# A change to a kernel

A Trainium2 kernel in raw Bass. Each change is traced through the code before it is run; then its result is given, and at the end why.

## The inputs

From the reference program:

~~~python
kernel_name = 'mk_vit_tower_postln_d1_tok_img1024_r4_8a078d'
~~~

The reference program's inputs, by name, type and shape:

~~~text
x: float32 [16, 3, 96, 96]
L0_tok_W: float32 [768, 256]
L0_attn_ln1_g: float32 [256]
L0_attn_ln1_b: float32 [256]
L0_attn_Wqkv: float32 [256, 768]
L0_attn_bqkv: float32 [768]
L0_attn_Wo: float32 [256, 256]
L0_attn_bo: float32 [256]
L0_attn_ln2_g: float32 [256]
L0_attn_ln2_b: float32 [256]
L0_attn_W1: float32 [256, 1024]
L0_attn_b1: float32 [1024]
L0_attn_W2: float32 [1024, 256]
L0_attn_b2: float32 [256]
L0_ffn_W1: float32 [8, 256, 1024]
L0_ffn_b1: float32 [8, 1024]
L0_ffn_W2: float32 [8, 1024, 256]
L0_ffn_b2: float32 [8, 256]
L0_ffn_Wr: float32 [256, 8]
L0_ffn_br: float32 [8]
~~~

## The kernel

This version passes the check below. Parts that the changes do not touch are left out, as marked.

~~~python
from contextlib import ExitStack
import numpy as np
import concourse.bass as bass
from concourse.bass import ds
from concourse import mybir
ALU = mybir.AluOpType
ACT = mybir.ActivationFunctionType
F32 = mybir.dt.float32
BF16 = mybir.dt.bfloat16
I32 = mybir.dt.int32
AX = mybir.AxisListType.X
P = 128
IMGS, SEQ, D, H, HD = 16, 36, 256, 16, 16
TOK = IMGS * SEQ
KT = D // P
TILES = [(t, min(P, TOK - t)) for t in range(0, TOK, P)]
NT = len(TILES)
PATCH_K = 3 * 16 * 16 // P
F = 1024
FT = F // P
E = 8
PAIRS = IMGS // 2
EARLY_IMGS = 2 * P // SEQ // 2 * 2
HG = 2
HP = H // HG
PW = 2 * SEQ
VW = HG * HD
PARTS = ((0, 2 * P), (2 * P, TOK))
LATE = NT - 2
SL = 32
PER = 2
CAP = PER * SL
GP = P // SL
FG = F // GP
FIXED = E * PER
SPARE = max(k + (TOK - k * CAP - k) // SL for k in range(1, E + 1) if TOK >= k * (CAP + 1))
RF = FIXED // GP
RD = -(-SPARE // GP)
NR = RF + RD
FIRST = 0
ASKED = [r for r in range(1, RF)] + [FIRST] + [r for r in range(RF, NR)]
BW = F + D
FAR = 4096.0
EXP_W = KT * F + FT * D
ROW_W = D + 2
EPS = 1e-5
NEG = -1e30
def const_layout():
    at, out = 0, {}
    for name, w in (("ident", P), ("headmask", 4), ("cos", NT * HD), ("sin", NT * HD), ("before", P), ("ones", P),
                    ("vmask", D), ("causal", 8 * SEQ), ("id64", 64), ("tokno", NT), ("tokid", 2 * NT), ("thr", E * GP * RD),
                    ("earlier", E * E), ("spareno", GP * RD * E), ("slotno", P), ("eidx", E), ("home", E),
                    ("away", E), ("roundno", RD), ("owner", FIXED), ("part", 1)):
        out[name] = (at, at + w)
        at += w
    return out, at
def shape_constants():
# ... lines 58 to 60 left out
    def put(name, a):
        lo, hi = lay[name]
        c[:, lo:hi] = np.broadcast_to(a, (P,) + a.shape[1:]).reshape(P, hi - lo)
    put("ident", np.eye(P))
    put("headmask", ((p[:, None] % 64) // HD == np.arange(4)[None, :]).astype(np.float32))
    inv = 1.0 / 10000.0 ** (np.arange(0, HD, 2, dtype=np.float32) / np.float32(HD))
    pos = ((p[:, None] + P * np.arange(NT)[None, :]) % SEQ).astype(np.float32)
    ang = pos[:, :, None] * np.concatenate([inv, inv]).astype(np.float32)[None, None, :]
    sign = np.where(np.arange(HD) < HD // 2, -1.0, 1.0)
    put("cos", np.cos(ang))
# ... lines 71 to 77 left out
    put("causal", np.tile(ca, (1, 8)))
    put("id64", (q[:, None] == np.arange(64)[None, :]).astype(np.float32))
    put("tokno", p[:, None] + P * np.arange(NT)[None, :] + 1.0)
    put("thr", np.tile(CAP + SL * np.arange(GP * RD), E)[None, :])
# ... lines 82 to 86 left out
    put("home", CAP * np.arange(E)[None, :])
    put("away", RF * P - CAP - CAP * np.arange(E)[None, :])
    put("roundno", GP * np.arange(RD)[None, :])
    put("owner", (np.arange(FIXED) // PER)[None, :])
    put("part", np.where((p // SL != 1) & (p % SL < E), p % SL, -1)[:, None])
    return c
def tower(nc, xT_d, tokw_d, wqkv_d, wo_d, w1_d, w2_d, we_d, wr_d, rows_d, cols_d, eb_d, const_d, out_d):
    ctx = ExitStack()
    with ctx:
        def sb(name, shape, dt=F32):
            return ctx.enter_context(nc.sbuf_tensor(name, shape, dt))
        def sem(name):
            return ctx.enter_context(nc.semaphore(name))
        lay, cw = const_layout()
        const = sb("const", [P, cw])
        def cst(name):
            return const[:, lay[name][0]:lay[name][1]]
        ident = cst("ident")
        tok_dram = nc.dram_tensor("token_rows", [TOK + 1, ROW_W], F32, kind="Internal").ap()
        v_dram = nc.dram_tensor("v_scratch", [TOK, D], F32, kind="Internal").ap()
        RES = 2
# ... lines 108 to 110 left out
        def carve(n):
            at[0] += n
            assert at[0] <= (E - RES) * EXP_W
            return early[:, at[0] - n:at[0]]
# ... lines 115 to 129 left out
        biasb = sb("biasb", [P, BW], BF16)
        mine = sb("mine", [P, NR * P], BF16)
        rows = sb("rows", [P, 5 * D + E])
        cols = sb("cols", [P, 4 * KT + FT])
# ... lines 134 to 136 left out
        x2 = carve(NT * D).rearrange("p (i c) -> p i c", i=NT)
        nT = sb("nT", [P, KT, TOK])
        oT = nT
        bst = sb("bst", [P, NT, 6])
        mv = sb("mv", [P, NT, 2])
        nw = sb("nw", [P, 4, NT])
        scr = sb("scr", [P, 6336 + 576 + 16])
        nrm = [x2, pay, pay]
        qk = scr[:, 0:1024].rearrange("p (b n) -> p b n", b=2)
        ropec = scr[:, 1024:2048].rearrange("p (b n) -> p b n", b=2)
        ropes = scr[:, 2048:3072].rearrange("p (b n) -> p b n", b=2)
        bias = scr[:, 1024:1024 + BW]
        vt = mid
        QTW = TOK + 32
        qT = scr[:, 3584:3584 + KT * QTW].rearrange("p (t n) -> p t n", t=KT)
        pT = scr[:, 4800:4800 + 2 * HP * PW].rearrange("p (b g n) -> p b g n", b=2, g=HP)
        hidT = scr[:, 2304:2304 + FT * TOK].rearrange("p (k n) -> p k n", k=FT)
        xeT = scr[:, 1280:1280 + 2 * KT * P].rearrange("p (b k n) -> p b k n", b=2, k=KT)
        eh = scr[:, 1792:1792 + GP * FG].rearrange("p (s n) -> p s n", s=GP)
        ehT = scr[:, 2816:2816 + 2 * GP * FG].rearrange("p (b s n) -> p b s n", b=2, s=GP)
        xr = scr[:, 4864:4864 + NR * ROW_W].rearrange("p (r c) -> p r c", r=NR)
        perm = scr[:, 0:NT * P].rearrange("p (i n) -> p i n", i=NT)
        permb = scr[:, NT * P:2 * NT * P].bitcast(BF16).rearrange("p (b i n) -> p b i n", b=2, i=NT)
        ez = [res[:, b, :] for b in (0, 2)]
        eout = [res[:, b, :] for b in (1, 3, 4)]
        blank = sb("blank", [1, ROW_W])
        est = sb("est", [P, 2, 16])
        eti = sb("eti", [P, 3], I32)
        lg = sb("lg", [P, NT, E])
        lmax = sb("lmax", [P, NT])
        first = sb("first", [P, NT, E])
        gate = sb("gate", [P, NT])
        onehot = sb("onehot", [P, NT, E])
        onehotb = sb("onehotb", [P, NT, E], BF16)
        beforeb = sb("beforeb", [P, P], BF16)
# ... lines 172 to 180 left out
        more = sb("more", [P, RD + 1])
        row = sb("row", [P, NT])
        pos = sb("pos", [P, NT])
        tokb = sb("tokb", [P, NT, 2], BF16)
        tidi = sb("tidi", [P, NR], I32)
        mx = sb("mx", [P, 2, H])
        rinv = sb("rinv", [P, 2, KT * PW])
        caus = sb("caus", [P, 8 * SEQ], BF16)
        id64 = sb("id64b", [P, 64], BF16)
        score = [ctx.enter_context(nc.psum_tensor(f"bank{b}{b + 1}", [P, 1024], F32)) for b in (0, 2)]
        bank = [score[b // 2][:, (b % 2) * 512:(b % 2 + 1) * 512] for b in range(4)]
        bank45 = ctx.enter_context(nc.psum_tensor("bank45", [P, 1024], F32))
        bank += [bank45[:, 0:512], bank45[:, 512:1024]]
        bank67 = ctx.enter_context(nc.psum_tensor("bank67", [P, 1024], F32))
# ... lines 195 to 252 left out
        permb_ready = sem("permb_ready")
        tid_mm = sem("tid_mm")
        tid_ready = sem("tid_ready")
        pay_ready = sem("pay_ready")
        meta_ready = sem("meta_ready")
        xr_in = [sem(f"xr_in{r}") for r in range(NR)]
        perm_ready = sem("perm_ready")
        mine_ready = sem("mine_ready")
        slot_ready = sem("slot_ready")
        gather_mm = sem("gather_mm")
        gather_ready = sem("gather_ready")
        turn_mm = sem("turn_mm")
        turn_ready = sem("turn_ready")
# ... lines 266 to 275 left out
        def inverse_root(eng, link, vh, y, a, b, var, fused=True):
# ... lines 277 to 279 left out
            for _ in range(3):
                if fused and y.shape[1] == 1:
                    link(eng.scalar_tensor_tensor(out=b, in0=y, scalar=y, in1=vh, op0=ALU.mult, op1=ALU.mult))
                else:
                    link(eng.tensor_tensor(a, y, y, ALU.mult))
                    link(eng.tensor_tensor(b, a, vh, ALU.mult))
                if fused:
                    link(eng.scalar_tensor_tensor(out=y, in0=b, scalar=1.5, in1=y, op0=ALU.add, op1=ALU.mult))
                else:
                    link(eng.tensor_scalar(b, b, 1.5, None, ALU.add))
                    link(eng.tensor_tensor(y, b, y, ALU.mult))
        def rounds_in_use(eng):
            eng.wait_ge(meta_ready, 2)
            return eng.value_load(metai[0:1, GP * RD:GP * RD + 1], min_val=RF, max_val=NR)
        def w1_of(e, g, k):
            at = e * EXP_W + (g * KT + k) * FG
            return we[:, at:at + FG]
        def w2_of(e, j):
            at = e * EXP_W + KT * F + j * D
            return we[:, at:at + D]
        def place(r, s):
            return s // PER + GP // PER * r if r < RF else (r - RF) % 2 * GP + s
        @block.sync
        def _(sp):
# ... lines 304 to 316 left out
            for i, (t0, n) in enumerate(TILES):
                sp.wait_ge(vt_ready, i + 1)
                sp.dma_start(v_dram[t0:t0 + n, :], vt[0:n, i, :]).then_inc(vt_out[i], 16)
                if i in (2, NT - 1):
                    part = 0 if i == 2 else 1
                    lo, hi = (0, EARLY_IMGS) if part == 0 else (EARLY_IMGS, IMGS)
                    for t in range(2) if part == 0 else range(2, NT):
                        sp.wait_ge(vt_out[t], 16)
                    for j in range(HG):
                        sp.dma_start(vrep[SEQ * j:SEQ * (j + 1), lo:hi, :],
                                     v_dram.rearrange("(i k) c -> k i c", k=SEQ)[:, lo:hi, :])\
                            .then_inc(vrep_in[part], 16)
            sp.wait_ge(bias_clear, 1)
# ... lines 330 to 342 left out
            sp.dma_start(tok_dram[1 + whole * P:, :], pay[0:TOK - whole * P, whole, :]).then_inc(rows_out, 16)
            n_rounds = rounds_in_use(sp)
            def owner(k):
                return sp.value_load(metai[0:1, k:k + 1], min_val=0, max_val=E - 1)
            def spare_up(k, e):
                at = k % (2 * GP) * EXP_W
                sp.dma_start(we[:, at:at + KT * F], we_d[ds(e, 1), :, 0:KT * F].rearrange("o p c -> (o p) c"))\
                    .then_inc(spare_w1[k % (2 * GP)], 16)
            def spare_down(k, e):
                at = k % (2 * GP) * EXP_W + KT * F
                sp.dma_start(we[:, at:at + FT * D], we_d[ds(e, 1), :, KT * F:EXP_W].rearrange("o p c -> (o p) c"))\
                    .then_inc(spare_w2[k % (2 * GP)], 16)
# ... lines 355 to 380 left out
            for k in (6, 7):
                spare_down(k, o67[k - 6])
            for r in range(RF + 2, NR):
                with sp.If(n_rounds > r):
                    for k in range(GP * (r - RF), GP * (r - RF + 1)):
                        e = owner(k)
                        if k % GP == 0:
# ... lines 388 to 393 left out
        def _(pe):
            def transpose_tile(l, i):
                t0, n = TILES[i]
                b = bank[(1 if l == 2 else 5) + i % 2]
                pe.wait_ge(nrm_ready[l], i + 1)
                if i >= 2:
                    pe.wait_ge(nT_ready[l], i - 1)
                for k in range(KT):
                    last = pe.transpose(b[:, k * P:k * P + n], nrm[l][0:n, i, k * P:(k + 1) * P], ident[0:n, 0:n])
                last.then_inc(nT_mm[l], 1)
            def embed(i, k):
                t0, n = TILES[i]
                last = pe.matmul(bank[i][0:n, 0:D], xT[:, k, t0:t0 + n], tokw[:, k, :],
                                 start=(k == 0), stop=(k == PATCH_K - 1))
                if k == PATCH_K - 1:
                    last.then_inc(tok_mm, 1)
# ... lines 410 to 421 left out
            def project_qk(i):
# ... lines 423 to 431 left out
                for k in range(KT):
                    last = pe.matmul(bank[2 * (i % 2)][0:n, :], nT[:, k, t0:t0 + n], wqkv[:, k, 0:2 * D],
                                     start=(k == 0), stop=(k == KT - 1))
                last.then_inc(qk_mm, 1)
            def project_v(i):
                t0, n = TILES[i]
                dst = bank[6 if i == NT - 1 else 2 * (i % 2) + 1]
                for k in range(KT):
                    last = pe.matmul(dst[0:n, 0:D], nT[:, k, t0:t0 + n], wqkv[:, k, 2 * D:3 * D],
                                     start=(k == 0), stop=(k == KT - 1))
                last.then_inc(v_mm, 1)
            def turn_qk(i):
                t0, n = TILES[i]
                pe.wait_ge(rope_ready, i + 1)
                if i == 0:
                    pe.wait_ge(res_ready, NT)
                else:
                    pe.wait_ge(qT_ready, i)
                    pe.wait_ge(km_ready, i)
                for j, dst in enumerate((bank[4][:, 0:P], bank[4][:, P:2 * P], bank[7][:, 0:P], bank[4][:, 2 * P:3 * P])):
                    last = pe.transpose(dst[:, 0:n], ropec[0:n, i % 2, j * P:(j + 1) * P], ident[0:n, 0:n])
                last.then_inc(qkT_mm, 1)
            transpose_tile(0, 1)
# ... lines 455 to 489 left out
            def turn_probs(p):
                pe.wait_ge(prob_ready, p + 1)
                if p >= 1:
                    pe.wait_ge(pT_ready, p)
                else:
                    pe.wait_ge(nT_ready[0], NT)
                    pe.wait_ge(qT_ready, NT)
                    pe.wait_ge(km_ready, NT)
                for g in range(HP):
                    last = pe.transpose(bank45[0:HG * SEQ, g * P:(g + 1) * P],
                                        prob[:, p % 2, g * HG * SEQ:(g + 1) * HG * SEQ], ident)
                last.then_inc(pT_mm, 1)
# ... lines 502 to 521 left out
            def out_proj(i):
                t0, n = TILES[i]
                if i == 0:
                    pe.wait_ge(mlp_in, 64)
                    pe.wait_ge(dif_ready, PAIRS)
                if i == 3:
                    pe.wait_ge(pT_ready, PAIRS)
                pe.wait_ge(oT_ready, -(-(t0 + n) // (2 * SEQ)))
                for k in range(KT):
                    last = pe.matmul(bank[i][0:n, 0:D], oT[:, k, t0:t0 + n], wo[:, k, :],
                                     start=(k == 0), stop=(k == KT - 1))
                last.then_inc(wo_mm, 1)
# ... lines 534 to 556 left out
            for s, (h0, h1) in enumerate(PARTS):
                pe.wait_ge(nT_ready[1], -(-h1 // P))
                for j in range(FT):
# ... lines 560 to 566 left out
                    for k in range(KT):
                        last = pe.matmul(bank[q % 4][:, 0:h1 - h0], w1[:, k, j * P:(j + 1) * P],
                                         nT[:, k, h0:h1], start=(k == 0), stop=(k == KT - 1))
                    last.then_inc(up_mm, 1)
            for i, (t0, n) in enumerate(TILES):
                pe.wait_ge(hid_ready, FT if t0 + n <= PARTS[0][1] else 2 * FT)
                if i == 0:
                    pe.wait_ge(x2_ready, NT)
# ... lines 575 to 580 left out
            def logits(i):
                t0, n = TILES[i]
                if i == 0:
                    pe.wait_ge(rows_in, 16)
                pe.matmul(bank[3][0:n, i * E:(i + 1) * E], cst("ones")[0:1, 0:n], rows[0:1, 5 * D:],
                          start=True, stop=False)
                pe.wait_ge(nT_ready[2], i + 1)
                for k in range(KT):
                    last = pe.matmul(bank[3][0:n, i * E:(i + 1) * E], nT[:, k, t0:t0 + n], wr[:, k, :],
                                     start=False, stop=(k == KT - 1))
                return last
# ... lines 592 to 594 left out
                logits(i - 1)
            last = logits(NT - 1)
            last.then_inc(logit_mm, 1)
            pe.wait_ge(onehot_ready, 1)
            pe.wait_ge(bf_ready, 3)
            for i in range(NT + 1):
                for j in range(min(i + 1, NT)):
                    last = pe.matmul(bank[4][:, i * E:(i + 1) * E], beforeb[:, :] if j == i else onesb[:, :],
                                     onehotb[:, j, :], start=(j == 0), stop=(j == min(i, NT - 1)))
            last.then_inc(rank_mm, 1)
            def number(q):
                pe.wait_ge(permb_ready, q + 1)
                dst = bank[5 if q == 0 else 7][:, 2 * P + q:2 * P + q + 1]
                for i, (t0, n) in enumerate(TILES):
                    for c in range(2):
                        last = pe.matmul(dst, permb[0:n, q % 2, i, :], tokb[0:n, i, c:c + 1],
                                         start=(i == c == 0), stop=(i == NT - 1 and c == 1))
                last.then_inc(tid_mm, 1)
            def gather():
                for k in range(KT):
                    for i, (t0, n) in enumerate(TILES):
                        if k == 0 and i in (0, 2):
                            pe.wait_ge(perm_ready, 1 if i == 0 else 2)
                        last = pe.matmul(bank[6 + k][:, 0:P], pay[0:n, i, k * P:(k + 1) * P],
                                         perm[0:n, i, :], start=(i == 0), stop=(i == NT - 1))
                    last.then_inc(gather_mm, 1)
                    if k == 0:
                        number(0)
            def turn(r):
                pe.wait_ge(xr_in[r], 16)
                if r > 1:
                    pe.wait_ge(turn_ready, r - 1)
                for k in range(KT):
                    last = pe.transpose(bank[6][:, k * P:(k + 1) * P], xr[:, r, k * P:(k + 1) * P], ident)
                last.then_inc(turn_mm, 1)
            def up_bias(r):
                for s in range(GP):
                    if r:
                        pe.wait_ge(eh_ready[s], r)
                    for g in range(GP):
                        pe.matmul(bank[s][g * SL:(g + 1) * SL, 0:FG], mine[:, r * P + s * SL:r * P + (s + 1) * SL],
                                  biasb[:, g * FG:(g + 1) * FG], start=True, stop=False)
            def up(r):
                for s in range(GP):
                    e = place(r, s)
                    if r < RF:
                        pe.wait_ge(we_in[e], 16)
                    else:
                        pe.wait_ge(spare_w1[e], 16 * ((r - RF) // 2 + 1))
                    for k in range(KT):
                        for g in range(GP):
                            last = pe.matmul(bank[s][g * SL:(g + 1) * SL, 0:FG],
                                             xeT[:, r % 2, k, s * SL:(s + 1) * SL], w1_of(e, g, k),
                                             start=False, stop=(k == KT - 1))
                    last.then_inc(up_slot[s], 1)
            def down(r):
                y = bank[4 + r % 2]
                if r >= 2:
                    pe.wait_ge(y_read, r - 1)
                for s in range(GP):
                    pe.matmul(y[s * SL:(s + 1) * SL, 0:D], mine[:, r * P + s * SL:r * P + (s + 1) * SL],
                              biasb[:, F:BW], start=True, stop=False)
                for j in range(FT):
                    for s in range(GP):
                        if j == 0:
                            if r >= RF:
                                pe.wait_ge(spare_w2[place(r, s)], 16 * ((r - RF) // 2 + 1))
                            pe.wait_ge(ehT_ready[s], r + 1)
                        last = pe.matmul(y[s * SL:(s + 1) * SL, 0:D], ehT[:, r % 2, s, j * SL:(j + 1) * SL],
                                         w2_of(place(r, s), j), start=False, stop=(j == FT - 1))
                last.then_inc(round_mm, 1)
            pe.wait_ge(shift_ready, 1)
            gather()
            pe.wait_ge(mine_ready, 1)
            pe.wait_ge(bias_split, 3)
            up_bias(0)
            pe.wait_ge(gather_ready, KT)
            up(0)
            number(1)
            number(2)
            turn(1)
            up_bias(1)
            pe.wait_ge(turn_ready, 1)
            up(1)
            number(3)
            number(4)
            n_rounds = rounds_in_use(pe)
            turn(2)
            down(0)
            up_bias(2)
            pe.wait_ge(turn_ready, 2)
            up(2)
            number(5)
            number(6)
            turn(3)
            down(1)
            up_bias(3)
            pe.wait_ge(turn_ready, 3)
            up(3)
            number(7)
            for r in range(RF, NR):
                with pe.If(n_rounds > r):
                    turn(r)
                if r - 2 < RF:
                    down(r - 2)
                else:
                    with pe.If(n_rounds > r - 2):
                        down(r - 2)
                with pe.If(n_rounds > r):
                    if r == RF:
                        pe.wait_ge(slot_ready, 1)
                    up_bias(r)
                    pe.wait_ge(turn_ready, r)
                    up(r)
            for r in range(NR - 2, NR):
                with pe.If(n_rounds > r):
                    down(r)
        @block.vector
        def _(v):
            count = [0]
            def link(ins):
                count[0] += 1
                ins.then_inc(dve, 1)
                v.wait_ge(dve, count[0])
            def mark(ins):
                count[0] += 1
                ins.then_inc(dve, 1)
            seen = [0]
            def stats(src, i):
                n = TILES[i][1]
                seen[0] += 1
                link(v.bn_stats(bst[0:n, i, :], src[0:n, i, :]))
                v.bn_aggr(mv[0:n, i, :], bst[0:n, i, :]).then_inc(stat_ready, 1)
            def normalise(l, src, lo, hi, by_pool=0):
                if by_pool:
                    v.wait_ge(root_ready, by_pool)
                else:
                    v.wait_ge(stat_ready, seen[0])
                    vh, y, a, b = (nw[:, j, lo:hi] for j in range(4))
                    inverse_root(v, link, vh, y, a, b, mv[:, lo:hi, 1])
                for i in range(lo, hi):
                    n = TILES[i][1]
                    v.tensor_scalar(nrm[l][0:n, i, 0:D], src[0:n, i, :], mv[0:n, i, 0:1], nw[0:n, 1, i:i + 1],
                                    ALU.subtract, ALU.mult).then_inc(nrm_ready[l], 1)
            def empty_qk(i):
                n = TILES[i][1]
                v.wait_ge(qk_mm, i + 1)
                if i == 0:
                    v.wait_ge(rows_in, 16)
                if i >= 2:
                    v.wait_ge(ropec_ready, i - 1)
                v.tensor_tensor(qk[0:n, i % 2, :], bank[2 * (i % 2)][0:n, :], rows[0:n, 0:2 * D],
                                ALU.add).then_inc(qk_ready, 1)
            def empty_v(i):
                n = TILES[i][1]
                src = bank[6 if i == NT - 1 else 2 * (i % 2) + 1]
                v.wait_ge(v_mm, i + 1)
                v.tensor_tensor(vt[0:n, i, :], src[0:n, 0:D], rows[0:n, 2 * D:3 * D],
                                ALU.add).then_inc(vt_ready, 1)
            def rotate(i):
                n = TILES[i][1]
                v.wait_ge(qk_ready, i + 1)
                if i >= 2:
                    v.wait_ge(rope_ready, i - 1)
                q4 = qk[0:n, i % 2, :].rearrange("p (h a c) -> p h a c", a=2, c=HD // 2)
                s4 = ropes[0:n, i % 2, :].rearrange("p (h a c) -> p h a c", a=2, c=HD // 2)
                sn = cst("sin")[0:n, i * HD:(i + 1) * HD].rearrange("p (o a c) -> p o a c", o=1, a=2)
                for a in range(2):
                    last = v.tensor_tensor(s4[:, :, a, :], q4[:, :, 1 - a, :],
                                           sn[:, :, a, :].broadcast_to((n, 2 * H, HD // 2)), ALU.mult)
                last.then_inc(ropes_ready, 1)
            def mask_keys(i):
                t0, n = TILES[i]
                v.wait_ge(qkT_mm, i + 1)
                src = bank[7][:, 0:n].rearrange("p (o n) -> p o n", o=1).broadcast_to((P, 4, n))
                hm = cst("headmask").rearrange("p (h o) -> p h o", o=1).broadcast_to((P, 4, n))
                v.tensor_tensor(km[:, 0, :, t0:t0 + n], src, hm, ALU.mult).then_inc(km_ready, 1)
            link(v.memset(mv[:, :, :], 1.0))
            link(v.memset(onehotb[:, :, :], 0.0))
            for lo, hi in ((0, 1), (1, 3), (3, NT)):
                for i in range(lo, hi):
                    v.wait_ge(res_ready, i + 1)
                    stats(res, i)
                if lo < 3:
                    normalise(0, res, lo, hi)
            v.wait_ge(const_in, 32)
            for i in range(NT):
# ... lines 782 to 793 left out
            def soft_in(p):
                v.wait_ge(score_mm, p + 1)
                if p >= 2:
                    v.wait_ge(prob_ready, p - 1)
                s4 = score[p % 2][:, :].rearrange("p (b n) -> p b n", b=2)[:, :, 0:8 * SEQ]\
                    .rearrange("p b (h k) -> p b h k", k=SEQ)
                link(v.tensor_reduce(mx[:, p % 2, :].rearrange("p (b h) -> p b h", b=2), s4, AX, ALU.max))
                v.tensor_tensor(dif[:, p % 2, :].rearrange("p (b h k) -> p b h k", b=2, k=SEQ), s4,
                                mx[:, p % 2, :].rearrange("p (b h o) -> p b h o", b=2, o=1)
                                .broadcast_to((P, 2, 8, SEQ)), ALU.subtract).then_inc(dif_ready, 1)
            def soft_out(p):
                v.wait_ge(av_mm, p + 1)
                b = bank[6 + p % 2]
                link(v.reciprocal(rinv[:, p % 2, :], b[:, KT * PW:2 * KT * PW]))
                v.tensor_tensor(oT[:, :, p * PW:(p + 1) * PW], b[:, 0:KT * PW].rearrange("p (t n) -> p t n", t=KT),
                                rinv[:, p % 2, :].rearrange("p (t n) -> p t n", t=KT), ALU.mult).then_inc(oT_ready, 1)
            def add_x2(i):
                n = TILES[i][1]
                v.wait_ge(wo_mm, i + 1)
                v.wait_ge(mid_ready, i + 1)
                v.tensor_tensor(x2[0:n, i, :], bank[i][0:n, 0:D], mid[0:n, i, :], ALU.add).then_inc(x2_ready, 1)
                v.wait_ge(x2_ready, i + 1)
                stats(x2, i)
# ... lines 817 to 831 left out
            link(v.tensor_copy(biasb[:, :], bias[:, :]))
            for lo in (2 * SL, 3 * SL):
                link(v.tensor_tensor(bias[lo:, :], bias[lo:, :], biasb[lo:, :], ALU.subtract))
                link(v.tensor_copy(biasb[lo:, :], bias[lo:, :]))
            v.sem_inc(bias_split, 3)
            for lo, hi in ((0, 2), *((i, i + 1) for i in range(2, NT))):
                for i in range(lo, hi):
                    n = TILES[i][1]
                    v.wait_ge(down_mm, i + 1)
                    v.wait_ge(hx_ready, i + 1)
                    link(v.tensor_tensor(mid[0:n, i, :], bank[(4 + i) % 8][0:n, 0:D], res[0:n, i, :], ALU.add))
                    stats(mid, i)
                normalise(2, mid, lo, hi)
            lgb = [P, NT, E]
            v.tensor_copy(pay[:, :, D + 1], cst("tokno")).then_inc(pay_ready, 1)
# ... lines 847 to 855 left out
            link(v.scalar_tensor_tensor(out=first[:, :, :], in0=first[:, :, :], scalar=-float(E), in1=eidx,
                                        op0=ALU.mult, op1=ALU.add))
            link(v.tensor_reduce(row[:, :], first[:, :, :], AX, ALU.min))
            chosen = row[:, :].rearrange("p (i o) -> p i o", o=1).broadcast_to(lgb)
            v.tensor_tensor(onehotb[:, 0:full, :], first[:, 0:full, :], chosen[:, 0:full, :], ALU.is_equal)
            v.tensor_tensor(onehotb[0:last_n, full, :], first[0:last_n, full, :], chosen[0:last_n, full, :],
# ... lines 862 to 865 left out
            v.reciprocal(pay[:, :, D], gate[:, :]).then_inc(pay_ready, 1)
            link(v.tensor_scalar(seat[:, :], row[:, :], float(CAP), float(CAP * E), ALU.mult, ALU.add))
            v.wait_ge(rank_mm, 1)
            ranks = bank[4][:, 0:NT * E].rearrange("p (i e) -> p i e", e=E)
            link(v.tensor_tensor(first[:, :, :], ranks, onehot[:, :, :], ALU.mult))
            link(v.tensor_reduce(row[:, :], first[:, :, :], AX, ALU.add))
            mark(v.tensor_scalar(over[:, :], row[:, :], float(CAP), FAR, ALU.is_ge, ALU.mult))
            link(v.tensor_tensor(seat[:, :], row[:, :], seat[:, :], ALU.add))
            link(v.tensor_tensor(row[:, :], seat[:, :], over[:, :], ALU.add))
            def place_rows(lo, hi):
                v.tensor_tensor(perm[:, lo:hi, :],
                                row[:, lo:hi].rearrange("p (i o) -> p i o", o=1).broadcast_to((P, hi - lo, P)),
                                cst("slotno").rearrange("p (o n) -> p o n", o=1).broadcast_to((P, hi - lo, P)),
                                ALU.is_equal).then_inc(perm_ready, 1)
            def ask(q, where):
                if q >= 2:
                    v.wait_ge(tid_mm, q - 1)
                v.scalar_tensor_tensor(out=permb[:, q % 2, :, :],
                                       in0=where[:, :].rearrange("p (i o) -> p i o", o=1).broadcast_to((P, NT, P)),
                                       scalar=float(-P * ASKED[q]),
                                       in1=cst("slotno").rearrange("p (o n) -> p o n", o=1).broadcast_to((P, NT, P)),
                                       op0=ALU.add, op1=ALU.is_equal).then_inc(permb_ready, 1)
            def told(lo, hi):
                v.wait_ge(tid_mm, hi)
                v.tensor_copy(tidi[:, lo:hi], bank[5 if lo == 0 else 7][:, 2 * P + lo:2 * P + hi]).then_inc(tid_ready, 1)
            place_rows(0, 2)
            place_rows(2, NT)
            ask(0, row)
            tb = tmp[:, :].rearrange("p (e j) -> p e j", e=E)
            counts = bank[4][:, NT * E:(NT + 1) * E].rearrange("p (e o) -> p e o", o=1)
            link(v.tensor_tensor(tb, counts.broadcast_to((P, E, GP * RD)), cst("thr").rearrange("p (e j) -> p e j", e=E),
                                 ALU.is_gt))
            link(v.tensor_reduce(cnt[:, 1, :], tb, AX, ALU.add))
            t8 = tmp[:, 0:E * E].rearrange("p (a b) -> p a b", a=E)
            link(v.tensor_tensor(t8, cnt[:, 1, :].rearrange("p (o e) -> p o e", o=1).broadcast_to((P, E, E)),
                                 cst("earlier").rearrange("p (a b) -> p a b", a=E), ALU.mult))
            link(v.tensor_reduce(cnt[:, 3, :], t8, AX, ALU.add))
            link(v.scalar_tensor_tensor(out=cnt[:, 0, :], in0=cnt[:, 3, :], scalar=float(SL), in1=cst("away"),
                                        op0=ALU.mult, op1=ALU.add))
            link(v.tensor_tensor(first[:, :, :], cnt[:, 0, :].rearrange("p (o e) -> p o e", o=1).broadcast_to(lgb),
                                 onehot[:, :, :], ALU.mult))
            link(v.tensor_reduce(away[:, :], first[:, :, :], AX, ALU.add))
            link(v.scalar_tensor_tensor(out=away[:, :], in0=over[:, :], scalar=1.0 / FAR, in1=away[:, :],
                                        op0=ALU.mult, op1=ALU.mult))
            link(v.tensor_tensor(pos[:, :], seat[:, :], away[:, :], ALU.add))
            told(0, 1)
            link(v.tensor_tensor(cnt[:, 2, :], cnt[:, 3, :], cnt[:, 1, :], ALU.add))
            tc = tmp[:, :].rearrange("p (c e) -> p c e", e=E)
            mark(v.tensor_tensor(tc, cnt[:, 2, :].rearrange("p (o e) -> p o e", o=1).broadcast_to((P, GP * RD, E)),
                                 cst("spareno").rearrange("p (c e) -> p c e", e=E), ALU.is_le))
            link(v.tensor_tensor(more[:, 0:RD], cnt[:, 2, E - 1:E].broadcast_to((P, RD)), cst("roundno"), ALU.is_gt))
            mark(v.tensor_reduce(meta[:, :], tc, AX, ALU.add))
            link(v.tensor_reduce(more[:, RD:RD + 1], more[:, 0:RD], AX, ALU.add))
            v.tensor_scalar(metai[:, 0:GP * RD], meta[:, :], float(E - 1), None, ALU.min).then_inc(meta_ready, 1)
            v.tensor_scalar(metai[:, GP * RD:GP * RD + 1], more[:, RD:RD + 1], float(RF), None, ALU.add)\
                .then_inc(meta_ready, 1)
            for k in range(KT):
                v.wait_ge(gather_mm, k + 1)
                v.tensor_copy(xeT[:, 0, k, :], bank[6 + k][:, 0:P]).then_inc(gather_ready, 1)
            v.tensor_scalar(mine[:, RF * P:NR * P].rearrange("p (s n) -> p s n", n=SL),
                            meta[:, :].rearrange("p (s o) -> p s o", o=1).broadcast_to((P, GP * RD, SL)),
                            cst("part"), None, ALU.is_equal).then_inc(slot_ready, 1)
            ask(1, pos)
            ask(2, pos)
            n_rounds = rounds_in_use(v)
            def turn_hidden(r):
                for s in range(GP):
                    v.wait_ge(eh_ready[s], r + 1)
                    if r >= 2:
                        v.wait_ge(round_mm, r - 1)
                    v.transpose(ehT[:, r % 2, s, :], eh[:, s, :]).then_inc(ehT_ready[s], 1)
            closed = [0]
            def close(ins):
                closed[0] += 1
                ins.then_inc(fin, 1)
                v.wait_ge(fin, closed[0])
            def finish(r):
                z, st, o = ez[r % 2], est[:, r % 2, :], r % 3
                v.wait_ge(xr_in[r], 16)
                v.wait_ge(round_mm, r + 1)
                v.scalar_tensor_tensor(out=z, in0=bank[4 + r % 2][:, 0:D], scalar=xr[:, r, D:D + 1],
                                       in1=xr[:, r, 0:D], op0=ALU.mult, op1=ALU.add).then_inc(y_read, 1)
                v.wait_ge(y_read, r + 1)
                close(v.bn_stats(st[:, 0:6], z))
                v.tensor_scalar(st[:, 12:13], xr[:, r, D + 1:D + 2], 0.0, 2.0 * TOK, ALU.is_equal, ALU.mult)
                close(v.bn_aggr(st[:, 6:8], st[:, 0:6]))
                inverse_root(v, close, st[:, 8:9], st[:, 9:10], st[:, 10:11], st[:, 11:12], st[:, 7:8])
                if r >= 3:
                    v.wait_ge(out_st[o], 16 * (r // 3))
                v.scalar_tensor_tensor(out=eti[:, o:o + 1], in0=xr[:, r, D + 1:D + 2], scalar=-1.0,
                                       in1=st[:, 12:13], op0=ALU.add, op1=ALU.add).then_inc(eout_ready, 1)
                v.tensor_scalar(eout[o], z, st[:, 6:7], st[:, 9:10], ALU.subtract, ALU.mult).then_inc(eout_ready, 1)
            turn_hidden(0)
            told(1, 3)
            ask(3, pos)
            ask(4, pos)
            turn_hidden(1)
            told(3, 5)
            ask(5, pos)
            ask(6, pos)
            finish(0)
            turn_hidden(2)
            told(5, 7)
            ask(7, pos)
            finish(1)
            turn_hidden(3)
            told(7, 8)
            finish(2)
            for r in range(RF, NR):
                with v.If(n_rounds > r):
                    turn_hidden(r)
                if r - 1 < RF:
                    finish(r - 1)
                else:
                    with v.If(n_rounds > r - 1):
                        finish(r - 1)
            with v.If(n_rounds > NR - 1):
                finish(NR - 1)
        @block.scalar
        def _(a):
            def keep_tokens(i):
                n = TILES[i][1]
                a.wait_ge(tok_mm, i + 1)
                a.activation(res[0:n, i, :], bank[i][0:n, 0:D], ACT.Copy).then_inc(res_ready, 1)
            def affine_T(l, i, g, b):
                t0, n = TILES[i]
                a.wait_ge(nT_mm[l], i + 1)
                for k in range(KT):
                    last = a.activation(nT[:, k, t0:t0 + n], bank[5 + i % 2][:, k * P:k * P + n], ACT.Identity,
                                        scale=cols[:, g * KT + k:g * KT + k + 1],
                                        bias=cols[:, b * KT + k:b * KT + k + 1])
                last.then_inc(nT_ready[l], 1)
            def copy_qT(i):
                t0, n = TILES[i]
                a.wait_ge(qkT_mm, i + 1)
                for h in range(4):
                    a.activation(km[:, 1, h, t0:t0 + n], bank[4][:, 2 * P:2 * P + n], ACT.Copy,
                                 scale=cst("headmask")[:, h:h + 1])
                a.activation(qT[:, :, t0:t0 + n], bank[4][:, 0:2 * P].rearrange("p (t n) -> p t n", t=KT)[:, :, 0:n],
                             ACT.Copy).then_inc(qT_ready, 1)
            for i in range(NT - 1):
                keep_tokens(i)
# ... lines 1008 to 1018 left out
            def exps(p):
                a.wait_ge(dif_ready, p + 1)
                if p >= 2:
                    a.wait_ge(pT_mm, p - 1)
                a.activation(prob[:, p % 2, :], dif[:, p % 2, :], ACT.Exp, scale=float(HD) ** -0.5)\
                    .then_inc(prob_ready, 1)
            def copy_pT(p):
                a.wait_ge(pT_mm, p + 1)
                if p >= 2:
                    a.wait_ge(av_mm, p - 1)
                a.activation(pT[0:HG * SEQ, p % 2, :, :].rearrange("p g (i n) -> p (g i) n", i=2),
                             bank45[0:HG * SEQ, :].rearrange("p (g n) -> p g n", n=64)[:, :, 0:SEQ],
                             ACT.Copy).then_inc(pT_ready, 1)
            for p in range(PAIRS + 1):
                if p >= 2:
# ... lines 1034 to 1048 left out
            for i, (t0, n) in enumerate(TILES):
                a.wait_ge(nT_mm[2], i + 1)
                a.activation(nT[:, :, t0:t0 + n],
                             bank[1 + i % 2][:, 0:2 * P].rearrange("p (t n) -> p t n", t=KT)[:, :, 0:n], ACT.Copy)\
                    .then_inc(nT_ready[2], 1)
            a.wait_ge(shift_ready, 1)
            a.activation(lg[:, :, :], lg[:, :, :], ACT.Exp).then_inc(expl_ready, 1)
            a.activation(table[:, :], cst("ones")[:, 0:1], ACT.Gelu)
            def hidden(r):
                for s in range(GP):
                    a.wait_ge(up_slot[s], r + 1)
                    if r:
                        a.wait_ge(ehT_ready[s], r)
                    a.activation(eh[:, s, :], bank[s][:, 0:FG], ACT.Gelu).then_inc(eh_ready[s], 1)
            def keep_turned(r):
                a.wait_ge(turn_mm, r)
                a.activation(xeT[:, r % 2, :, :].rearrange("p k n -> p (k n)"), bank[6][:, 0:KT * P], ACT.Copy)\
                    .then_inc(turn_ready, 1)
            hidden(0)
            n_rounds = rounds_in_use(a)
            for r in range(1, RF):
                keep_turned(r)
                hidden(r)
            for r in range(RF, NR):
                with a.If(n_rounds > r):
                    keep_turned(r)
                    hidden(r)
        @block.gpsimd
        def _(g):
            g.memset(blank[:, :], 0.0).then_inc(blank_ready, 1)
            g.wait_ge(const_in, 32)
            g.tensor_copy(beforeb[:, :], cst("before")).then_inc(bf_ready, 1)
            g.tensor_copy(onesb[:, :], cst("ones")).then_inc(bf_ready, 1)
            g.tensor_copy(tokb[:, :, :].rearrange("p i c -> p (i c)"), cst("tokid")).then_inc(bf_ready, 1)
            g.tensor_copy(caus[:, :], cst("causal")).then_inc(mask_ready, 1)
            g.tensor_copy(id64[:, :], cst("id64")).then_inc(mask_ready, 1)
            g.memset(qT[:, :, TOK:QTW], 0.0).then_inc(qpad_ready, 1)
            count = [0]
            def link(ins):
                count[0] += 1
                ins.then_inc(pl, 1)
                g.wait_ge(pl, count[0])
            def roots(lo, hi, stats):
                g.wait_ge(stat_ready, stats)
                vh, y, a, b = (nw[:, j, lo:hi] for j in range(4))
                inverse_root(g, link, vh, y, a, b, mv[:, lo:hi, 1], fused=False)
                g.sem_inc(root_ready, 1)
            roots(3, NT, NT)
# ... lines 1097 to 1108 left out
            R = HG * SEQ
# ... lines 1110 to 1122 left out
            g.memset(bias[:, :], 0.0).then_inc(bias_clear, 1)
            g.tensor_scalar(mine[:, 0:RF * P].rearrange("p (s n) -> p s n", n=SL),
                            cst("owner").rearrange("p (s o) -> p s o", o=1).broadcast_to((P, FIXED, SL)),
                            cst("part"), None, ALU.is_equal).then_inc(mine_ready, 1)
            roots(0, 2, NT + 2)
            for i, (t0, n) in enumerate(TILES):
                g.wait_ge(x2_ready, i + 1)
                link(g.tensor_tensor(res[0:n, i, :], res[0:n, i, :], x2[0:n, i, :], ALU.add))
                g.tensor_tensor(res[0:n, i, :], res[0:n, i, :], rows[0:n, 4 * D:5 * D], ALU.add).then_inc(hx_ready, 1)
            def fetch(q, told):
                r = ASKED[q]
                g.wait_ge(tid_ready, told)
                g.indirect_dma_start(xr[:, r, :], None, tok_dram, bass.IndirectOffsetOnAxis(tidi[:, q:q + 1], 0))\
                    .then_inc(xr_in[r], 16)
            g.wait_ge(rows_out, 16 * 3)
            fetch(0, 1)
            n_rounds = rounds_in_use(g)
            fetch(1, 2)
            fetch(2, 2)
            fetch(3, 3)
            with g.If(n_rounds > ASKED[4]):
                fetch(4, 3)
            def store(r):
                o = r % 3
                g.wait_ge(eout_ready, 2 * r + 2)
                g.indirect_dma_start(out_d, bass.IndirectOffsetOnAxis(eti[:, o:o + 1], 0), eout[o], None,
                                     bounds_check=TOK - 1, oob_is_err=False).then_inc(out_st[o], 16)
            store(0)
            for q in (5, 6):
                with g.If(n_rounds > ASKED[q]):
                    fetch(q, 4)
            store(1)
            with g.If(n_rounds > ASKED[7]):
                fetch(7, 5)
            store(2)
            store(3)
            for r in range(RF - 3, RF):
                g.wait_ge(out_st[r % 3], 16 * (r // 3 + 1))
            for r in range(RF, NR):
                with g.If(n_rounds > r):
                    store(r)
                    g.wait_ge(out_st[r % 3], 16 * (r // 3 + 1))
def kernel(x, L0_tok_W, L0_attn_ln1_g, L0_attn_ln1_b, L0_attn_Wqkv, L0_attn_bqkv, L0_attn_Wo, L0_attn_bo,
           L0_attn_ln2_g, L0_attn_ln2_b, L0_attn_W1, L0_attn_b1, L0_attn_W2, L0_attn_b2, L0_ffn_W1, L0_ffn_b1,
           L0_ffn_W2, L0_ffn_b2, L0_ffn_Wr, L0_ffn_br):
    import concourse.bacc as bacc
    from concourse.bass_utils import run_bass_kernel_spmd
    def on_partitions(w):
        w = np.asarray(w)
        return w.reshape(-1, P, w.shape[-1]).transpose(1, 0, 2)
# ... lines 1173 to 1194 left out
    args = [nc.dram_tensor(k + "_in", a.shape, F32, kind="ExternalInput").ap() for k, a in arrays.items()]
    out = nc.dram_tensor("out", (TOK, D), F32, kind="ExternalOutput").ap()
# ... lines 1197 to 1200 left out
~~~

## The check

Each version is built for the chip and then run in the instruction-level simulator with its race detector on. The run must end, and the outputs must be finite and agree with the reference within bounds. A version can fail by a data race, a semaphore race, a deadlock, NaN or inf, wrong values, a read of memory that it has not written, or a refusal by the build. The simulator fills memory that was never written with NaN and refuses most reads of bytes that still belong to an earlier tile.

## Change 1, to the kernel above

~~~diff
--- before.py
+++ after.py
@@ -156,7 +156,10 @@
         ehT = scr[:, 2816:2816 + 2 * GP * FG].rearrange("p (b s n) -> p b s n", b=2, s=GP)
         xr = scr[:, 4864:4864 + NR * ROW_W].rearrange("p (r c) -> p r c", r=NR)
         perm = scr[:, 0:NT * P].rearrange("p (i n) -> p i n", i=NT)
-        permb = scr[:, NT * P:2 * NT * P].bitcast(BF16).rearrange("p (b i n) -> p b i n", b=2, i=NT)
+        AW = NT * P // 2
+        spots = [scr[:, NT * P + b * AW:NT * P + (b + 1) * AW] for b in range(2)]
+        spots += [nT[:, :, :].rearrange("p k n -> p (k n)")[:, b * AW:(b + 1) * AW] for b in range(3)]
+        permb = [a.bitcast(BF16).rearrange("p (i n) -> p i n", i=NT) for a in spots]
         ez = [res[:, b, :] for b in (0, 2)]
         eout = [res[:, b, :] for b in (1, 3, 4)]
         blank = sb("blank", [1, ROW_W])
@@ -604,10 +607,10 @@
             last.then_inc(rank_mm, 1)
             def number(q):
                 pe.wait_ge(permb_ready, q + 1)
-                dst = bank[5 if q == 0 else 7][:, 2 * P + q:2 * P + q + 1]
+                dst = bank[5 if q < 2 else 7][:, 2 * P + q:2 * P + q + 1]
                 for i, (t0, n) in enumerate(TILES):
                     for c in range(2):
-                        last = pe.matmul(dst, permb[0:n, q % 2, i, :], tokb[0:n, i, c:c + 1],
+                        last = pe.matmul(dst, permb[q % len(permb)][0:n, i, :], tokb[0:n, i, c:c + 1],
                                          start=(i == c == 0), stop=(i == NT - 1 and c == 1))
                 last.then_inc(tid_mm, 1)
             def gather():
@@ -620,6 +623,7 @@
                     last.then_inc(gather_mm, 1)
                     if k == 0:
                         number(0)
+                        number(1)
             def turn(r):
                 pe.wait_ge(xr_in[r], 16)
                 if r > 1:
@@ -636,6 +640,9 @@
                                   biasb[:, g * FG:(g + 1) * FG], start=True, stop=False)
             def up(r):
                 for s in range(GP):
+                    if r == 0 and s == 2:
+                        number(2)
+                        number(3)
                     e = place(r, s)
                     if r < RF:
                         pe.wait_ge(we_in[e], 16)
@@ -670,28 +677,23 @@
             up_bias(0)
             pe.wait_ge(gather_ready, KT)
             up(0)
-            number(1)
-            number(2)
             turn(1)
             up_bias(1)
             pe.wait_ge(turn_ready, 1)
             up(1)
-            number(3)
-            number(4)
             n_rounds = rounds_in_use(pe)
+            for q in range(4, NR):
+                number(q)
             turn(2)
             down(0)
             up_bias(2)
             pe.wait_ge(turn_ready, 2)
             up(2)
-            number(5)
-            number(6)
             turn(3)
             down(1)
             up_bias(3)
             pe.wait_ge(turn_ready, 3)
             up(3)
-            number(7)
             for r in range(RF, NR):
                 with pe.If(n_rounds > r):
                     turn(r)
@@ -878,19 +880,23 @@
                                 cst("slotno").rearrange("p (o n) -> p o n", o=1).broadcast_to((P, hi - lo, P)),
                                 ALU.is_equal).then_inc(perm_ready, 1)
             def ask(q, where):
-                if q >= 2:
-                    v.wait_ge(tid_mm, q - 1)
-                v.scalar_tensor_tensor(out=permb[:, q % 2, :, :],
+                if q >= len(permb):
+                    v.wait_ge(tid_mm, q - len(permb) + 1)
+                v.scalar_tensor_tensor(out=permb[q % len(permb)],
                                        in0=where[:, :].rearrange("p (i o) -> p i o", o=1).broadcast_to((P, NT, P)),
                                        scalar=float(-P * ASKED[q]),
                                        in1=cst("slotno").rearrange("p (o n) -> p o n", o=1).broadcast_to((P, NT, P)),
                                        op0=ALU.add, op1=ALU.is_equal).then_inc(permb_ready, 1)
             def told(lo, hi):
                 v.wait_ge(tid_mm, hi)
-                v.tensor_copy(tidi[:, lo:hi], bank[5 if lo == 0 else 7][:, 2 * P + lo:2 * P + hi]).then_inc(tid_ready, 1)
+                v.tensor_copy(tidi[:, lo:hi], bank[5 if lo < 2 else 7][:, 2 * P + lo:2 * P + hi]).then_inc(tid_ready, 1)
             place_rows(0, 2)
             place_rows(2, NT)
             ask(0, row)
+            ask(1, row)
+            told(0, 2)
+            ask(2, row)
+            ask(3, row)
             tb = tmp[:, :].rearrange("p (e j) -> p e j", e=E)
             counts = bank[4][:, NT * E:(NT + 1) * E].rearrange("p (e o) -> p e o", o=1)
             link(v.tensor_tensor(tb, counts.broadcast_to((P, E, GP * RD)), cst("thr").rearrange("p (e j) -> p e j", e=E),
@@ -908,7 +914,6 @@
             link(v.scalar_tensor_tensor(out=away[:, :], in0=over[:, :], scalar=1.0 / FAR, in1=away[:, :],
                                         op0=ALU.mult, op1=ALU.mult))
             link(v.tensor_tensor(pos[:, :], seat[:, :], away[:, :], ALU.add))
-            told(0, 1)
             link(v.tensor_tensor(cnt[:, 2, :], cnt[:, 3, :], cnt[:, 1, :], ALU.add))
             tc = tmp[:, :].rearrange("p (c e) -> p c e", e=E)
             mark(v.tensor_tensor(tc, cnt[:, 2, :].rearrange("p (o e) -> p o e", o=1).broadcast_to((P, GP * RD, E)),
@@ -919,14 +924,12 @@
             v.tensor_scalar(metai[:, 0:GP * RD], meta[:, :], float(E - 1), None, ALU.min).then_inc(meta_ready, 1)
             v.tensor_scalar(metai[:, GP * RD:GP * RD + 1], more[:, RD:RD + 1], float(RF), None, ALU.add)\
                 .then_inc(meta_ready, 1)
-            for k in range(KT):
-                v.wait_ge(gather_mm, k + 1)
-                v.tensor_copy(xeT[:, 0, k, :], bank[6 + k][:, 0:P]).then_inc(gather_ready, 1)
+            told(2, 4)
             v.tensor_scalar(mine[:, RF * P:NR * P].rearrange("p (s n) -> p s n", n=SL),
                             meta[:, :].rearrange("p (s o) -> p s o", o=1).broadcast_to((P, GP * RD, SL)),
                             cst("part"), None, ALU.is_equal).then_inc(slot_ready, 1)
-            ask(1, pos)
-            ask(2, pos)
+            ask(4, pos)
+            ask(5, pos)
             n_rounds = rounds_in_use(v)
             def turn_hidden(r):
                 for s in range(GP):
@@ -956,20 +959,14 @@
                                        in1=st[:, 12:13], op0=ALU.add, op1=ALU.add).then_inc(eout_ready, 1)
                 v.tensor_scalar(eout[o], z, st[:, 6:7], st[:, 9:10], ALU.subtract, ALU.mult).then_inc(eout_ready, 1)
             turn_hidden(0)
-            told(1, 3)
-            ask(3, pos)
-            ask(4, pos)
+            ask(6, pos)
+            ask(7, pos)
             turn_hidden(1)
-            told(3, 5)
-            ask(5, pos)
-            ask(6, pos)
+            told(4, NR)
             finish(0)
             turn_hidden(2)
-            told(5, 7)
-            ask(7, pos)
             finish(1)
             turn_hidden(3)
-            told(7, 8)
             finish(2)
             for r in range(RF, NR):
                 with v.If(n_rounds > r):
@@ -1064,6 +1061,9 @@
                 a.wait_ge(turn_mm, r)
                 a.activation(xeT[:, r % 2, :, :].rearrange("p k n -> p (k n)"), bank[6][:, 0:KT * P], ACT.Copy)\
                     .then_inc(turn_ready, 1)
+            for k in range(KT):
+                a.wait_ge(gather_mm, k + 1)
+                a.activation(xeT[:, 0, k, :], bank[6 + k][:, 0:P], ACT.Copy).then_inc(gather_ready, 1)
             hidden(0)
             n_rounds = rounds_in_use(a)
             for r in range(1, RF):
@@ -1136,26 +1136,20 @@
                     .then_inc(xr_in[r], 16)
             g.wait_ge(rows_out, 16 * 3)
             fetch(0, 1)
+            fetch(1, 1)
+            fetch(2, 2)
+            fetch(3, 2)
             n_rounds = rounds_in_use(g)
-            fetch(1, 2)
-            fetch(2, 2)
-            fetch(3, 3)
-            with g.If(n_rounds > ASKED[4]):
-                fetch(4, 3)
+            for q in range(RF, NR):
+                with g.If(n_rounds > ASKED[q]):
+                    fetch(q, 3)
             def store(r):
                 o = r % 3
                 g.wait_ge(eout_ready, 2 * r + 2)
                 g.indirect_dma_start(out_d, bass.IndirectOffsetOnAxis(eti[:, o:o + 1], 0), eout[o], None,
                                      bounds_check=TOK - 1, oob_is_err=False).then_inc(out_st[o], 16)
-            store(0)
-            for q in (5, 6):
-                with g.If(n_rounds > ASKED[q]):
-                    fetch(q, 4)
-            store(1)
-            with g.If(n_rounds > ASKED[7]):
-                fetch(7, 5)
-            store(2)
-            store(3)
+            for r in range(RF):
+                store(r)
             for r in range(RF - 3, RF):
                 g.wait_ge(out_st[r % 3], 16 * (r // 3 + 1))
             for r in range(RF, NR):
~~~

### Trace

1. Hunks in order.
 - Views: `permb` becomes a list of five views, two in `scr` and three in `nT`, each `AW` words.
 - `number`: `q < 2` writes bank 5, the rest bank 7; the view index is `q % 5`.
 - `gather`: `number(1)` joins `number(0)` between k=0 and k=1.
 - `up`: at r=0, s=2, `number(2)` and `number(3)`.
 - PE main list: `number(4)` to `number(7)` follow `rounds_in_use(pe)`.
 - `ask`/`told`: reuse distance 5; bank 5 for `lo < 2`; asks 1 to 3 take `row`; `told(0, 2)` comes early.
 - Vector list: `told(0,1)` and the `xeT` copies go; `told(2,4)`, `ask(4..7)` and `told(4,NR)` are placed.
 - Scalar: the `xeT` copies from banks 6 and 7, incrementing `gather_ready`.
 - GpSimd: fetch thresholds 1,1,2,2, then 3; stores are grouped.

2. Constants. TOK=576, NT=5 with a last tile of 64 rows, RF=4. SPARE at k=1 is 1+511//32=16, so RD=4 and NR=8. `ASKED` is [1,2,3,0,4,5,6,7]. AW=320. The `scr` views cover 640:960 and 960:1280, the same bytes as the old pair. `nT` flattens to 2*576=1152 words, and its views end at 960. A view bitcast to BF16 has 640 elements = 5*128. Shapes agree and nothing runs over.

3. Is `nT` still in use when `ask(2, row)` writes it? Its last shown writer is Scalar (`nT_ready[2]`), and its last readers are the `logits` matmuls, which wait for it. `last.then_inc(rank_mm, 1)` sits on a later matmul, and the Trainium skill's tensor page says matmuls complete in program order. Vector passes `v.wait_ge(rank_mm, 1)` before any ask. No printed line uses `nT` or `oT` afterwards except through these views.

4. View reuse: `ask(5)` writes view 0 after `tid_mm` >= 1, `ask(6)` view 1 after 2, `ask(7)` view 2 after 3. Those counts are the ends of `number(0)`, `number(1)` and `number(2)`, the only readers. PE waits `permb_ready` >= q+1, and one engine posts the increments in order q=0..7.

5. Is `row` a valid source for rounds 2, 3 and 0? `seat` is e*64+rank. `row` adds 4096 for a token past its 64, while `pos` adds an `away` amount that puts it at 512 or above. Rounds 0 to 3 test slots 0 to 511, where only seated tokens match, and both arrays hold the same seat there. `row` is written under `link` before `place_rows` and is not rewritten before `ask(3)`. Values agree. Rounds 4 to 7 still use `pos`, linked before `ask(4)`.

6. First stretch by hand. Vector posts perm 1 and 2, asks 0 and 1, then waits `tid_mm` >= 2. PE does gather k=0, `number(0)`, `number(1)`: `permb_ready` 2 is already posted, so there is no cycle. `told(0, 2)` copies bank 5 columns 256:258 to `tidi[:, 0:2]`. The start in `number(1)` clears written bits of bank 5 but not the finished value of column 256, as the PSUM page of the Trainium skill says. During the copy PE goes on to bank 7.

7. The next write of bank 5 is `down(1)`. It follows `turn(1)`, which waits `xr_in[1]`, which comes from `fetch(0, 1)`, which waits `tid_ready` 1 from that same copy. The bank is free by then.

8. `xeT` on Scalar: k=0 waits `gather_mm` 1 and reads bank 6; k=1 waits 2 and reads bank 7. PE holds at `pe.wait_ge(gather_ready, KT)` before `up(0)`, hence before `number(2)` writes bank 7 and `turn(1)` writes bank 6. The target, `scr` 1280:1536, lies under `bias` (1024:2304), last used by Vector under `link` before `perm_ready`; gather waits `perm_ready`, so the Scalar write follows through `gather_mm`. An ACT.Copy from PSUM to SBUF in fp32 is legal. `keep_turned(2)` overwrites `xeT[0]` only after `turn_mm` 2, behind `up(0)`.

9. Can `told(2, 4)` wait for ever? It needs `number(3)`, placed at s=2 of `up(0)`. Before that PE needs `mine_ready`, `bias_split`, `gather_ready` and `we_in[0]`; asks 2 and 3 are posted earlier. Vector has already posted both `meta_ready` increments, so Scalar and Sync are not held at their `meta_ready` waits. The Sync lines that load experts are partly left out; expert 0 lies in the first RES experts, outside the carved area by `(E - RES) * EXP_W`, if `early` is the upper part as that size suggests. That placement is not printed.

10. Does splitting `up(0)` damage its open groups? They are in banks 0 to 3; the inserted numbers write bank 7 columns 258 and 259. A start flag clears bits only in its own bank, on the quadrants it writes, so the bias sums keep their bits.

11. Bank 7 read against writes: `told(2,4)` reads while PE proceeds in banks 2, 3, 6 and 0 to 3. `number(4)` waits `permb_ready` 5, posted by `ask(4)` after that read on Vector, whose queue the Trainium skill calls strict FIFO. `told(4, NR)` waits `tid_mm` 8, after which no PE line writes bank 7.

12. Bank 4: `counts` is now read after four asks. `down(0)` begins its bias matmuls without an `ehT` wait, but PE has passed `rounds_in_use(pe)`, that is `meta_ready` 2, whose chain consumes `counts` under `link`. Ordered.

13. Middle and end. `number(6)` and `number(7)` need asks 6 and 7, behind `turn_hidden(0)`. That needs `eh_ready` 1, hence only `up(0)`. `turn_hidden(1)` needs `hidden(1)`, from `up(1)`, also done before `number(4)`. So PE reaches `tid_mm` 8, then `turn(2)`, whose `xr_in[2]` comes from `fetch(1, 1)`. `finish(0)` needs `round_mm` 1 from `down(0)` and `xr_in[0]` from `fetch(3, 2)`; both exist.

14. GpSimd: fetches 4 to 7 wait `tid_ready` 3 = `told(4, NR)`, which precedes `finish(0)` and needs no store. Stores 0 to 3 then run; `finish(3)` waits `out_st[0]` 16 from `store(0)`, and `store(3)` waits `eout_ready` 8. No cycle, and the second increment of `out_st[0]` cannot precede that wait. The fetched rows of `xr` overlay `hidT`, whose PE reads ended before `down_mm` and so before any ask.

15. Removed waits: Vector loses its `gather_mm` waits. In the printed lines it later writes only `mine`, views, `ehT`, `est`, `eti`, and `res` slices, none of which gather reads. Whether an omitted Sync line relied on the old place of `gather_ready` is not visible.

16. Forecast: nothing found fails. The riskiest access is the write of `permb` views into `nT`, closed by `v.wait_ge(rank_mm, 1)`; next is the moved `xeT` copy, closed by `pe.wait_ge(gather_ready, KT)`. A pass is expected, with the omitted Sync lines as the remaining doubt.

Verdict before the run: it passes the check (chance of passing: 86 in 100).

### Result

The version passed the check.

## Why change 1 passed

A near version failed with a data race:

~~~text
PsumBankConflict: PSUM bank conflict (core 0): DVE READ(bank45) and the earlier PE WRITE(bank45) both use PSUM bank 5, partitions 0-31, and nothing orders them: the earlier instruction is PE instruction #597 and engine DVE is only synchronized with PE instructions through #584.
Prior Instruction I-1215 :  PE Matmult out=[dt.float32@bank45_set+769:[[1024, 128], [1, 1]]] in=[dt.bfloat16@tokb_set+7:[[10, 128], [1, 1]], dt.bfloat16@scr_set+2304:[[13856, 128], [1, 128]]] start_tensor_calc=False stop_tensor_calc=False tile_size=(128, 128) tile_position=(0, 0) 
[cut]
~~~

From that version to this one:

~~~diff
--- before.py
+++ after.py
@@ -624,4 +624,5 @@
                     if k == 0:
                         number(0)
+                        number(1)
             def turn(r):
                 pe.wait_ge(xr_in[r], 16)
@@ -672,5 +673,4 @@
             pe.wait_ge(shift_ready, 1)
             gather()
-            number(1)
             pe.wait_ge(mine_ready, 1)
             pe.wait_ge(bias_split, 3)
@@ -895,8 +895,7 @@
             ask(0, row)
             ask(1, row)
-            told(0, 1)
+            told(0, 2)
             ask(2, row)
             ask(3, row)
-            told(1, 2)
             tb = tmp[:, :].rearrange("p (e j) -> p e j", e=E)
             counts = bank[4][:, NT * E:(NT + 1) * E].rearrange("p (e o) -> p e o", o=1)
@@ -1138,11 +1137,11 @@
             g.wait_ge(rows_out, 16 * 3)
             fetch(0, 1)
-            fetch(1, 2)
-            fetch(2, 3)
-            fetch(3, 3)
+            fetch(1, 1)
+            fetch(2, 2)
+            fetch(3, 2)
             n_rounds = rounds_in_use(g)
             for q in range(RF, NR):
                 with g.If(n_rounds > ASKED[q]):
-                    fetch(q, 4)
+                    fetch(q, 3)
             def store(r):
                 o = r % 3
~~~

The place most likely to break is PSUM bank 5, where `number(0)` and `number(1)` write columns 256 and 257 and Vector then copies them out. In this version both numbers run inside `gather`, and the single copy `told(0, 2)` begins with `v.wait_ge(tid_mm, hi)`, hi=2. That count is the end of `number(1)`, so no PE write of bank 5 is left in flight, and the next one, `down(1)`, sits behind `turn(1)` and `xr_in[1]`.

The near version copied in `told(0, 1)`, that is at `tid_mm` 1, while `number(1)` could still be writing column 257 of the same bank. Its message names that pair: a DVE read of bank45 against PE #597, which writes `bank45_set+769` (512 + 256 + 1) from `tokb_set+7`, with DVE synchronised only through #584. Different columns do not help. The rule, in the message and the Trainium skill's PSUM page, goes by bank and partition quadrant, not by address.

The other moves hold in the code: the `nT` views follow `rank_mm`, and the `xeT` copies on Scalar finish before PE passes `pe.wait_ge(gather_ready, KT)` and reuses banks 6 and 7.

On a chip. No chip run of this version is shown, and a pass in the simulator leaves that open.

The trace in hindsight. The forecast was right. Step 6 decided it: `told(0, 2)` waits for `tid_mm` 2, and PE then goes on to bank 7. It argued mainly from written bits, yet its facts also close the bank conflict, together with step 7. Step 16 ranked the `nT` views and the `xeT` copy as riskiest and left out the bank 5 copy, where the near version failed. Step 2's "Shapes agree" recounts: 5 views of 320 words, 640 bf16 = 5*128, the last `nT` view ending at 960 of 1152. Step 15's list of what Vector "later writes only" is short: `told(2, 4)` and `told(4, NR)` also write `tidi`. `gather` does not read `tidi` either, so the step's conclusion stands. Step 9 rested on the unprinted placement of `early`, and step 15 on omitted Sync lines; the pass settles both for the simulator.

To carry over. When several small matmul results share a PSUM bank and another engine copies them out, check that the copy waits for the last matmul into that bank that can be in flight, not just the one that wrote the copied column.
